# A change to a kernel

A Trainium2 kernel in raw Bass. Each change is traced through the code before it is run; then its result is given, and at the end why.

## The inputs

The reference program's inputs, by name, type and shape:

~~~text
x: float32 [6250, 64]
src: int32 [206250]
dst: int32 [206250]
edge_attr_48: float32 [206250, 48]
edge_type_3: int32 [206250]
L0_gnn_u: float32 [1, 16]
L0_gnn_W1: float32 [112, 256]
L0_gnn_b1: float32 [256]
L0_gnn_W2: float32 [256, 64]
L0_gnn_b2: float32 [64]
L1_gnn_W: float32 [128, 64]
L1_gnn_b: float32 [64]
L2_gnn_W_att: float32 [64, 512]
L2_gnn_att_src: float32 [8, 64]
L2_gnn_att_dst: float32 [8, 64]
L2_gnn_bias_att: float32 [64]
L2_gnn_W1: float32 [64, 128]
L2_gnn_b1: float32 [128]
L2_gnn_W2: float32 [128, 64]
L2_gnn_b2: float32 [64]
L2_gnn_ln1_g: float32 [64]
L2_gnn_ln1_b: float32 [64]
L2_gnn_ln2_g: float32 [64]
L2_gnn_ln2_b: float32 [64]
L3_gnn_W_rel: float32 [3, 64, 64]
L3_gnn_W_self: float32 [64, 64]
L3_gnn_b_self: float32 [64]
~~~

## The kernel

This version passes the check below. Parts that the changes do not touch are left out, as marked.

~~~python
import concourse.bass as bass
from concourse import mybir
from contextlib import ExitStack
f32, i32, bf16 = mybir.dt.float32, mybir.dt.int32, mybir.dt.bfloat16
ALU = mybir.AluOpType
ACT = mybir.ActivationFunctionType
X = mybir.AxisListType.X
P = 128
D = 64
FE = 48
HEADS = 8
HD = HEADS * D
HALF = 26
NACC = 4
JB = 7
# ... lines 16 to 34 left out
ZB = 10
LN_EPS = 1e-5
def rows_of(n):
    a = n // 16 * 16
    return [(0, a), (a, n)] if a < n else [(0, n)]
class Chain:
    KINDS = ("c", "hw", "sw") + tuple(f"side{n}{t}" for n in range(4) for t in ("", "hw"))
# ... lines 42 to 45 left out
    def prepare(self):
        used = {s[2] for s in self.steps} | ({"c", "pace"} if self.loops else set())
        self.sem = {k: self.ctx.enter_context(self.nc.semaphore(f"{self.name}_{k}")) for k in sorted(used)}
# ... lines 49 to 54 left out
    def add(self, engine, fn, kind="c", n=1, join=False):
        self.steps.append((engine, fn, kind, n, join))
    def beside(self, engine, fn, dma=0, lane=0, join=False):
        assert not self.loops
        self.steps.append((engine, fn, f"side{lane}hw" if dma else f"side{lane}", dma or 1, join))
    def run(self, engine, eng):
        run_lanes([self], engine, eng)
    def emit(self, engine, eng, i):
        total, count = self.total(), dict.fromkeys(self.KINDS, 0)
        count["c"] = 1 if self.loops else 0
        before = "c"
        for n_step, (e, fn, kind, n, join) in enumerate(self.steps):
            if e == engine:
# ... lines 68 to 74 left out
                lanes = range(4) if join is True else join or (kind[4:5] if kind.startswith("side") else ())
# ... lines 76 to 108 left out
def build(nc, x, src, dst, edge_attr, edge_type, w0a, b0a, w0b, b0b, w1, b1, watt, att_s, att_d, batt, wf1, bf1, wf2,
          bf2, g1, be1, g2, be2, w3, b3, out):
    N, E = x.shape[0], src.shape[0]
    T = -(-E // (P * 2 * HALF)) * 2 * HALF
    EP = P * T
    J = -(-(N + 1) // (P * JB)) * JB
    NP = P * J
    HI = NP // P
    TF = E // P
    REST = E - TF * P
    DUMP = NP
    TAILE = E - (P - 1) * T
    PN, TAILN = N // J, N - N // J * J
    NB = NP // BD
# ... lines 123 to 125 left out
    TW = -(-T // P)
    TU = -(-T // QUAD)
# ... lines 128 to 130 left out
    KW4 = -(-(EP // P + NP // BN) // P)
# ... lines 132 to 134 left out
    assert TF == T - 1 and 0 < REST < P and 0 < TAILE <= T and HI <= P and PN == P - 1 and 0 < TAILN < J
    def dram(name, shape, dt=f32):
        return nc.dram_tensor(name, shape, dt).ap()
    acc_d = [dram(f"acc{k}", [NP + P, D]) for k in range(NACC)]
    h1_d = dram("h1_table", [NP, D])
    srcp_d = dram("src_padded", [EP + P], i32)
    dstp_d = dram("dst_padded", [EP + P], i32)
    srct_d = dram("src_by_column", [(T + HALF) * P])
    hx_d = dram("att_row_table", [NP, ROW])
    asd_d = dram("att_logit_table", [NP, 2 * HEADS])
    y3_d = dram("relation_table", [3 * NP, D])
    run_d = dram("running_sums", [EP, D])
    attout_d = dram("att_out_table", [NP, D])
# ... lines 148 to 151 left out
    cnt_d = dram("degree", [NP])
    end_d = dram("segment_end", [NP])
    quad_d = dram("quad_sums", [KP4, BN * D])
    keep_d = dram("quad_keep", [KP4])
    row_d = dram("quad_row_of_node", [NP])
    def per_node(t):
        return t.rearrange("(p j) f -> p j f", j=J)
    def per_edge(t):
        return t[0:EP, :].rearrange("(p t) f -> p t f", t=T)
    top = ExitStack()
    with top:
        def sb(name, shape, dt=f32, ctx=top):
            return ctx.enter_context(nc.sbuf_tensor(name, shape, dt))
        def sem(name, into=None):
            if into is None:
                return top.enter_context(nc.semaphore(name))
            into.append(nc.alloc_semaphore(name))
# ... lines 169 to 173 left out
        ps = [banks[:, b, :] for b in range(8)]
# ... lines 175 to 178 left out
        src_i = sb("src_i", [P, T], i32)
        same = sb("same_dst", [P, T])
        ident = sb("ident", [P, P])
        iota = sb("iota_row", [P, P])
        part_no = sb("partition_number", [P, 1])
        linkf = sb("link_dst", [P, 1])
# ... lines 185 to 194 left out
        def normalise(ch, dst_t, src_t, tmp, relu=True, gain=None, shift=None):
# ... lines 196 to 198 left out
            ch.add(V, lambda e, i: e.tensor_reduce(st[:, :], src_t[:, :, :], X, ALU.add))
            ch.add(V, lambda e, i: e.tensor_scalar(st[:, :], st[:, :], 1.0 / D, None, ALU.mult))
            ch.add(V, lambda e, i: e.tensor_tensor(dst_t[:, :, :], src_t[:, :, :], bc(s3, full), ALU.subtract))
            ch.add(V, lambda e, i: e.tensor_tensor(tmp[:, :, :], dst_t[:, :, :], dst_t[:, :, :], ALU.mult))
            ch.add(V, lambda e, i: e.tensor_reduce(st2[:, :], tmp[:, :, :], X, ALU.add))
            ch.add(V, lambda e, i: e.tensor_scalar(st2[:, :], st2[:, :], 1.0 / D, LN_EPS, ALU.mult, ALU.add))
            ch.add("scalar", lambda e, i: e.activation(st2[:, :], st2[:, :], ACT.Sqrt))
            ch.add(V, lambda e, i: e.reciprocal(st2[:, :], st2[:, :]))
            if relu:
                ch.add(V, lambda e, i: e.scalar_tensor_tensor(dst_t[:, :, :], dst_t[:, :, :], 0.0, bc(q3, full),
                                                              ALU.max, ALU.mult))
            else:
                ch.add(V, lambda e, i: e.tensor_tensor(dst_t[:, :, :], dst_t[:, :, :], bc(q3, full), ALU.mult))
            if gain is not None:
                ch.add(V, lambda e, i: e.tensor_tensor(dst_t[:, :, :], dst_t[:, :, :],
                                                       bc(gain[:, :].unsqueeze(1), full), ALU.mult))
                ch.add(V, lambda e, i: e.tensor_tensor(dst_t[:, :, :], dst_t[:, :, :],
# ... lines 216 to 230 left out
        def two_lanes(name, make):
            out = []
            for k, (lo, n) in enumerate(((0, 4), (4, JB - 4))):
                ch = chain(f"{name}{k}", J // JB)
                make(ch, k, lo, n, ps[4 * k:4 * k + 4])
                out.append(ch)
            return tuple(out)
        def transposes(src_t, width, n, bank):
            def fn(e, i):
                for j in range(n):
                    last = e.transpose(bank[0:width, j * P:(j + 1) * P], src_t[:, j, 0:width], ident[:, :])
# ... lines 242 to 248 left out
        srcs = sb("src_ints_and_floats", [P, 2 * (T + HALF)], f32, quads)
        src0, src0f = srcs[:, 0:T + HALF].bitcast(i32), srcs[:, T + HALF:2 * (T + HALF)]
        digits = sb("dst_digits", [P, 2 * T], f32, quads)
        dlo, dhi = digits[:, 0:T], digits[:, T:2 * T]
# ... lines 253 to 259 left out
        zero = sb("zero", [P, 1024], f32, l0)
        c0 = ExitStack()
        dst_i = sb("dst_i", [P, T], i32, c0)
        dtmp = sb("dst_tmp", [P, T], i32, c0)
        edge_d = sb("edge_of_runs", [P, 3], i32, c0)
        edge_f = sb("edge_of_runs_f", [P, 3], f32, c0)
        prevf = sb("prev_f", [P, 1], f32, c0)
        def load_runs(e, tile, flat):
            body = flat[0:(P - 1) * T].rearrange("(p t) -> p t", t=T)
            d = [e.dma_start(tile[a:b, :], body[a:b, :]) for a, b in rows_of(P - 1)]
            return d + [e.dma_start(tile[P - 1:P, 0:TAILE], flat[(P - 1) * T:E].unsqueeze(0))]
        def node_rows(e, tile, flat, back=False):
            body = flat[0:PN * J, :].rearrange("(p j) f -> p j f", j=J)
            pairs = [(tile[a:b, :, :], body[a:b, :, :]) for a, b in rows_of(PN)]
            pairs.append((tile[PN:PN + 1, 0:TAILN, :], flat[PN * J:N, :].unsqueeze(0)))
            return [e.dma_start(b, a) if back else e.dma_start(a, b) for a, b in pairs]
        ch = chain("setup")
        prev_d = sb("prev_d", [P, 1], i32, c0)
        def clear_floats(e, i):
            e.memset(xs[:, :, :], 0.0)
            e.memset(ident[:, :], 0.0)
            e.memset(lower[:, :], 1.0)
            e.memset(upper[:, :], 1.0)
            return e.memset(run[1][:, :, :], 0.0)
        ch.beside("gpsimd", clear_floats, lane=2)
        def clear(e, i):
            e.memset(src_i[:, :], 0)
            e.memset(dst_i[:, :], N)
            e.memset(src0[:, :], N)
            e.memset(zero[:, :], 0.0)
            e.memset(hist[:, :], 0.0)
            e.memset(prev_d[:, :], -1)
            return e.memset(edge_d[:, :], -1)
        ch.add("vector", clear)
        def zero_table(e, flat):
            w = flat.shape[1]
# ... lines 296 to 315 stand in the diff
                    e.dma_start(srcp_d[EP:EP + P].unsqueeze(0), src_i[0:1, 0:P]),
                    e.dma_start(dstp_d[EP:EP + P].unsqueeze(1), edge_d[:, 0:1])]
        ch.beside("sync", padded_out, 4, lane=1)
        def constants(e, i):
            e.iota(iota[:, :], [[1, P]], base=0, channel_multiplier=0, allow_small_or_imprecise_dtypes=True)
            e.iota(part_no[:, :], [[0, 1]], base=0, channel_multiplier=1, allow_small_or_imprecise_dtypes=True)
            e.iota(dumprow[:, :], [[0, 1]], base=DUMP, channel_multiplier=1, allow_small_or_imprecise_dtypes=True)
            e.affine_select(out=ident[:, :], in_=ident[:, :], compare_op=ALU.not_equal, fill=1.0, base=0,
                            pattern=[[-1, P]], channel_multiplier=1)
            e.affine_select(out=lower[:, :], in_=lower[:, :], compare_op=ALU.is_gt, fill=0.0, base=0,
                            pattern=[[-1, P]], channel_multiplier=1)
            return e.affine_select(out=upper[:, :], in_=upper[:, :], compare_op=ALU.is_gt, fill=0.0, base=0,
                                   pattern=[[1, P]], channel_multiplier=-1)
        ch.beside("gpsimd", constants, lane=2)
        V = "vector"
        def same_a(e, i):
            e.tensor_tensor(same[:, 1:T], dst_i[:, 1:T], dst_i[:, 0:T - 1], ALU.is_equal)
            e.tensor_tensor(same[:, 0:1], dst_i[:, 0:1], prev_d[:, :], ALU.is_equal)
            e.tensor_copy(edge_f[:, :], edge_d[:, :])
            e.tensor_copy(src0f[:, :], src0[:, :])
            return e.tensor_scalar(dtmp[:, :], dst_i[:, :], P - 1, None, ALU.bitwise_and)
        ch.add(V, same_a)
        ch.add(V, lambda e, i: e.tensor_copy(dlo[:, :], dtmp[:, :]))
        ch.add(V, lambda e, i: e.tensor_scalar(dtmp[:, :], dst_i[:, :], 7, None, ALU.logical_shift_right))
        ch.add(V, lambda e, i: e.tensor_copy(dhi[:, :], dtmp[:, :]))
# ... lines 341 to 347 stand in the diff
        NG = len(GROUPS)
        assert NG % 2 and 2 * HS % NACC == 0
        W0 = FE + 1
        ZA = -(-J // ZB)
        ZW = [min(ZB, J - a * ZB) * W0 for a in range(ZA)]
        HAT = ps[ZA - 1][:, 448:448 + HI]
        assert ZW[-1] <= 448 and ZA == 5
        nd = ExitStack()
        both = sb("both", [P, J, D + FE], f32, nd)
        part = sb("part", [P, J, D], f32, nd)
        cum = sb("cum", [P, P], f32, nd)
        before = sb("before", [P, 1], f32, nd)
        endf = sb("end_f", [P, J], f32, nd)
        cntz = sb("counted_on_pe", [P, J], f32, nd)
        hist_t = sb("hist_by_column", [P, HI], f32, nd)
        degf = sb("deg_f", [P, J], f32, nd)
        endtile_i = sb("tiles_through_i", [P, HEADS], i32, nd)
        block1 = sb("blocks_through", [P, HEADS], f32, nd)
        NC4 = P // BN
        cnt4 = sb("quad_edges", [P, NC4], f32, nd)
        num4_i = sb("quad_pieces_i", [P, NC4], i32, nd)
        num4 = sb("quad_pieces", [P, NC4], f32, nd)
        pad4 = sb("quad_padding", [P, NC4], f32, nd)
# ... lines 371 to 385 left out
        def z_out(e, i):
            for a in range(ZA):
# ... lines 388 to 394 left out
        tail0.add("tensor", lambda e, i: e.transpose(ps[5][0:HI, 0:P], hist_t[:, :], ident[:, :]))
# ... lines 396 to 402 left out
        tail0.add("sync", lambda e, i: [e.dma_start(end_d.rearrange("(a b) -> a b", b=P), cum[0:HI, :]),
                                        e.dma_start(cnt_d.rearrange("(a b) -> a b", b=P), hist[0:HI, :])], "hw", 2)
        tail0.add("sync", lambda e, i: [e.dma_start(endf[:, :], end_d.rearrange("(p j) -> p j", j=J)),
                                        e.dma_start(degf[:, :], cnt_d.rearrange("(p j) -> p j", j=J))], "hw", 2)
# ... lines 407 to 485 left out
        def quad_turn(e, i):
            for n in range(2):
                last = e.transpose(ps[5][:, n * KW4:(n + 1) * KW4], cum4[0:KW4, n, :], ident[0:KW4, 0:KW4])
# ... lines 489 to 498 left out
        tail0.add("sync", lambda e, i: [e.dma_start(row_d.rearrange("(a b) -> a b", b=P), node4[0:HI, :]),
                                        e.dma_start(keep_d.rearrange("(a b) -> a b", b=P), keep4[0:KW4, :])], "hw", 2)
        tail0.add("sync", lambda e, i: e.dma_start(row4_f[:, :], row_d.rearrange("(p j) -> p j", j=J)), "hw")
        tail0.add(V, lambda e, i: e.tensor_scalar(row4_i[:, :], row4_f[:, :], -float(BN), None, ALU.add))
        tail0.prepare()
        with ExitStack() as ctx:
# ... lines 505 to 514 left out
            dig = [sb(f"src_digits{h}", [P, NZ, ZA + 1], f32, ctx) for h in range(2)]
# ... lines 516 to 521 left out
            TT = -(-(T + HALF) // P)
            LOOPS = T // (2 * HALF)
# ... lines 524 to 531 left out
            place0 = [borrow(0, ZA * P, bf16).rearrange("p (a c) -> p a c", c=P) for k in range(2)]
# ... lines 533 to 535 left out
            digs = borrow(1, (HH + 1) * NZ * (ZA + 1))
            dig_v = digs[:, 0:HH * NZ * (ZA + 1)].rearrange("p (h r c) -> p h r c", r=NZ, c=ZA + 1)
            dig_i = borrow(1, HH * NZ, i32).rearrange("p (h r) -> p h r", r=NZ)
            dig_p, dig_j, dig_a = (borrow(1, HH * NZ).rearrange("p (h r) -> p h r", r=NZ) for n in range(3))
            src_z = src0f[:, 0:T].rearrange("p (h r) -> p h r", r=HALF)[:, :, HS:HALF]
# ... lines 541 to 546 left out
            s_add = [sem(f"l0_acc{k}") for k in range(NACC)]
            s_init, s_tail, s_pack = sem("l0_init"), sem("l0_tail"), sem("l0_packed")
            s_away, s_gap = sem("l0_digits_negated"), sem("l0_digit_distances")
            s_srow = [sem(f"l0_src_rows_loaded{h}") for h in range(2)]
            s_turn, s_turnc, s_turnst = (sem(f"l0_{n}") for n in ("src_turned", "src_turned_copied", "src_turned_stored"))
            assert TT * P >= T + HALF > (TT - 1) * P and 12 < TT < 17 and TT * P <= HS * P
            def turned_tiles(b):
                return range(4 * b, min(4 * b + 4, TT))
            def width(c):
                return min(P, T + HALF - c * P)
            attr_v = edge_attr[0:P * TF, :].rearrange("(p t) f -> p t f", t=TF)
            with nc.Block() as block:
                @block.sync
                def _(e):
                    def load(i, h, last=False):
                        e.wait_ge(s_pack, i * 2 + h + 1)
                        t0 = (i * 2 + h) * HALF
                        if last:
                            e.dma_start(attr[h][:, HALF - 1, :], zero[:, 0:FE]).then_inc(s_tail, 16)
                            e.wait_ge(s_tail, 16)
                            e.dma_start(attr[h][0:REST, HALF - 1, :], edge_attr[P * TF:E, :]).then_inc(s_tail, 16)
                            e.wait_ge(s_tail, 32)
                            e.dma_start(attr[h][:, 0:HALF - 1, :], attr_v[:, t0:TF, :]).then_inc(s_attr[h], 16)
                        else:
                            e.dma_start(attr[h][:, :, :], attr_v[:, bass.ds(t0, HALF), :]).then_inc(s_attr[h], 16)
                    def load_rows(i, h):
                        hh = i * 2 + h
# ... lines 574 to 589 stand in the diff
                            load_rows(i + 1, h)
                    load(LOOPS - 1, 0)
                    load_rows(LOOPS - 1, 0)
                    load(LOOPS - 1, 1, last=True)
                    load_rows(LOOPS - 1, 1)
                    load_rows(LOOPS, 0)
                    tail0.run("sync", e)
                @block.tensor
                def _(e):
# ... lines 599 to 607 stand in the diff
                        for c in turned_tiles(b):
# ... lines 609 to 614 stand in the diff
                        last.then_inc(s_hist, 1)
                    with e.Fori(0, LOOPS) as i:
                        for h in range(2):
                            hh = i * 2 + h
                            e.wait_ge(s_stage, hh + 1)
                            def sums(k):
                                lo, hi = GROUPS[k]
                                e.wait_ge(s_eq, hh * NG + k + 3)
                                e.wait_ge(s_val, hh * NG + k + 2)
                                if k == 0:
                                    e.wait_ge(s_pack, hh + 3)
                                for r in range(lo, hi):
                                    o = ps[6][:, (r - lo) * D:(r - lo + 1) * D]
                                    same_src = eq[(h + k) % 2][:, r - lo, :]
                                    last = e.matmul(o[:, 0:FE + 1], same_src, pack[h][:, r, :], start=True, stop=True)
                                last.then_inc(s_sum, 1)
                            def z_add(m):
                                e.wait_ge(s_spread, hh * NZ + m + 2)
                                for a in range(ZA):
                                    for n in range(SPLITS):
                                        last = e.matmul(ps[a][:, 0:ZW[a]], place0[(h * NZ + m) % 2][:, a, :],
                                                        spread0[(h * NZ + m) % 2][n].rearrange("p b f -> p (b f)")[:, 0:ZW[a]],
                                                        start=False, stop=False)
# ... lines 638 to 644 left out
                            sums(NG - 1)
                            for m in range(NG - 1, NZ):
                                z_add(m)
                    e.wait_ge(s_hot, HH * NG + 1)
                    counts(1)
                    e.wait_ge(s_psrc, (HH + 2) * NG + 1)
                    for a in range(ZA):
                        last = e.matmul(ps[a][:, :], ident[:, :], zero[:, 0:512], start=False, stop=True)
                    last.then_inc(s_hist, 1)
                    tail0.run("tensor", e)
                @block.vector
                def _(e):
                    e.tensor_copy(ps[7][:, 0:P], iota[:, :])
                    e.memset(digs[:, HH * NZ * (ZA + 1):(HH + 1) * NZ * (ZA + 1)], 0.0)
                    e.memset(ohlo[1][:, :, :], 0.0)
                    e.memset(ohhi[1][:, :, :], 0.0)
                    e.memset(one[:, :], 1.0)
                    for h in range(2):
                        e.memset(val[h][:, :, FE + 1:D], 0.0)
                        last = e.memset(pack[h][:, :, FE:FE + 1], 1.0)
                    last.then_inc(s_init, 1)
                    e.sem_inc(s_eq, 2)
                    e.sem_inc(s_hot, 1)
                    e.sem_inc(s_left, 2)
                    e.sem_inc(s_spread, 1)
                    e.wait_ge(s_init, 1)
                    e.tensor_scalar(dig_i, src_z, 21400.0, None, ALU.mult).then_inc(s_digits, 1)
                    e.wait_ge(s_digits, 1)
                    e.tensor_scalar(dig_i, dig_i, 20, None, ALU.logical_shift_right).then_inc(s_digits, 1)
                    e.wait_ge(s_digits, 2)
                    e.tensor_copy(dig_p, dig_i).then_inc(s_digits, 1)
                    e.wait_ge(s_digits, 3)
                    e.scalar_tensor_tensor(dig_j, dig_p, -float(J), src_z, ALU.mult, ALU.add).then_inc(s_digits, 1)
                    e.wait_ge(s_digits, 4)
                    e.tensor_scalar(dig_i, dig_j, 6554.0, None, ALU.mult).then_inc(s_digits, 1)
                    e.wait_ge(s_digits, 5)
                    e.tensor_scalar(dig_i, dig_i, 16, None, ALU.logical_shift_right).then_inc(s_digits, 1)
                    e.wait_ge(s_digits, 6)
                    e.tensor_copy(dig_a, dig_i).then_inc(s_digits, 1)
                    e.tensor_scalar(dig_p, dig_p, 1.0, None, ALU.add).then_inc(s_digits, 1)
                    e.wait_ge(s_digits, 8)
                    for a in range(ZA):
                        e.scalar_tensor_tensor(dig_v[:, :, :, a], dig_a, float(a), dig_p, ALU.is_equal, ALU.mult)
                    e.scalar_tensor_tensor(dig_v[:, :, :, ZA], dig_a, -float(ZB), dig_j, ALU.mult, ALU.add)\
                     .then_inc(s_digits, 1)
                    e.wait_ge(s_digits, 9)
                    e.tensor_scalar(dig_v[:, :, :, 0:ZA].rearrange("p h r c -> p (h r) c"),
                                    dig_v[:, :, :, 0:ZA].rearrange("p h r c -> p (h r) c"), -1.0, None, ALU.add)\
                     .then_inc(s_digits, 1)
                    def rest_one(hh, h):
                        e.wait_ge(s_high, 2 * hh + 1)
                        e.wait_ge(s_spread, hh * NZ + 1)
# ... lines 697 to 701 left out
                    def spread(hh, h, m):
# ... lines 703 to 707 left out
                        e.tensor_tensor(place0[b], bc(ps[7][:, 0:P].unsqueeze(1), [P, ZA, P]),
                                        bc(dig[h][:, m, 0:ZA].unsqueeze(2), [P, ZA, P]), ALU.is_equal)
                        for n, t in enumerate((pack[h][:, HS + m, :], left0[0][:, m, :], left0[1][:, m, :])):
                            last = e.scalar_tensor_tensor(spread0[b][n], bc(ps[7][:, 0:ZB].unsqueeze(2), [P, ZB, W0]),
                                                          dig[h][:, m, ZA:ZA + 1], bc(t.unsqueeze(1), [P, ZB, W0]),
# ... lines 713 to 727 left out
                                                           accum_out=dups[h][:, r:r + 1])
                                e.tensor_tensor(eq[m][:, 0:n, :], ps[5][:, 0:n * P].rearrange("p (r j) -> p r j", j=P),
                                                bc(sfs[h][:, lo:hi].unsqueeze(2), [P, n, P]), ALU.is_equal)\
                                 .then_inc(s_eq, 1)
                                if k == 0:
                                    rest_two(hh, h)
                                if k < NG - 1:
                                    spread(hh, h, k)
                            e.wait_ge(s_eq, (hh + 1) * NG + 2)
                            e.tensor_scalar(dups[h][:, :], dups[h][:, :], 0.0, None, ALU.is_equal).then_inc(s_dup, 1)
                            e.wait_ge(s_dup, hh * 3 + 1)
                            e.scalar_tensor_tensor(tgt[:, :], sfs[h][:, :], dumprow[:, 0:1], dups[h][:, :],
                                                   ALU.subtract, ALU.mult).then_inc(s_dup, 1)
                            e.wait_ge(s_dup, hh * 3 + 2)
                            e.tensor_scalar(tgt[:, :], tgt[:, :], dumprow[:, 0:1], None, ALU.add).then_inc(s_dup, 1)
                            e.wait_ge(s_dup, hh * 3 + 3)
                            e.wait_ge(s_vfree, hh + 1)
                            e.tensor_copy(idx[h][:, 0:HS], tgt[:, :]).then_inc(s_tgt, 1)
                            for m in range(NG - 1, NZ):
                                spread(hh, h, m)
                    e.wait_ge(s_hist, 2 * LOOPS + 3)
                    e.wait_ge(s_z, HH * NZ + 2)
                    e.wait_ge(s_dig, HH + 1)
# ... lines 751 to 759 stand in the diff
                        for c in turned_tiles(b):
# ... lines 761 to 766 stand in the diff
                        for n, t in enumerate((dlo, dhi)):
                            last = e.activation(away[n][:, :], t[:, bass.ds(hh * HALF, HALF)], ACT.Copy, scale=-1.0)
                        last.then_inc(s_away, 1)
                    def hots(hh, h, k):
                        a, b = HOTG[k]
                        if k == 0:
                            e.wait_ge(s_away, hh + 1)
                            e.wait_ge(s_hist, hh + 1)
                        e.wait_ge(s_hot, hh * NG + k + 1)
                        for n, w in enumerate((P, HI)):
                            for r in range(a, b):
                                last = e.activation(gap[n][:, r - a, :], iota[:, 0:w], ACT.Square, bias=away[n][:, r:r + 1])
                        last.then_inc(s_gap, 1)
                        e.wait_ge(s_gap, hh * NG + k + 1)
                        e.activation(ohlo[h][:, a:b, :], gap[0][:, 0:b - a, :], ACT.Relu, bias=one[:, 0:1], scale=-1.0)
                        e.activation(ohhi[h][:, a:b, :], gap[1][:, 0:b - a, :], ACT.Relu, bias=one[:, 0:1], scale=-1.0)\
                         .then_inc(s_hot, 1)
                    def rows(i, h, k):
                        lo, hi = GROUPS[k]
                        if k == 0:
                            e.wait_ge(s_srow[h], (i + 1) * 16)
                        e.wait_ge(s_eq, (i * 2 + h) * NG + k + 2)
                        e.copy(ps[5][:, 0:(hi - lo) * P], srow[h][:, lo * P:hi * P]).then_inc(s_psrc, 1)
                    def digits_of(hh, h):
                        e.wait_ge(s_spread, hh * NZ + 1)
                        e.copy(dig[1 - h][:, :, :], digs[:, bass.ds((hh + 1) * NZ * (ZA + 1), NZ * (ZA + 1))]
                               .rearrange("p (r c) -> p r c", c=ZA + 1)).then_inc(s_dig, 1)
                    e.wait_ge(s_digits, 10)
                    e.copy(dig[0][:, :, :], digs[:, 0:NZ * (ZA + 1)].rearrange("p (r c) -> p r c", c=ZA + 1)).then_inc(s_dig, 1)
                    rows(0, 0, 0)
                    with e.Fori(0, LOOPS) as i:
                        for h in range(2):
# ... lines 799 to 802 left out
                            e.copy(pack[h][:, :, 0:FE], attr[h][:, :, :]).then_inc(s_pack, 1)
                            e.wait_ge(s_pack, hh + 3)
                            e.wait_ge(s_left, 2 * hh + 1)
                            e.copy(high0[0], pack[h][:, HS:HALF, :]).then_inc(s_high, 1)
                            e.wait_ge(s_left, 2 * hh + 3)
                            e.copy(high0[1], left0[0]).then_inc(s_high, 1)
                            e.wait_ge(s_vfree, hh + 1)
                            for k, (lo, hi) in enumerate(GROUPS):
                                n = hi - lo
                                if k < NG - 1:
                                    rows(i, h, k + 1)
                                else:
                                    rows(i + h, 1 - h, 0)
                                e.wait_ge(s_sum, hh * NG + k + 1 + 2 * NG + 1)
                                e.copy(val[h][:, lo:hi, 0:FE + 1],
                                       ps[6][:, 0:n * D].rearrange("p (u f) -> p u f", f=D)[:, :, 0:FE + 1])\
                                 .then_inc(s_val, 1)
                                if k == 1:
                                    digits_of(hh, h)
                                if k == 0:
                                    negated(hh)
                                hots(hh, h, k)
                    tail0.run("scalar", e)
                @block.gpsimd
# ... lines 827 to 832 stand in the diff
                        for h in range(2):
                            hh = i * 2 + h
                            e.wait_ge(s_tgt, hh + 3)
                            e.wait_ge(s_val, (hh + 1) * NG + 2)
                            for r in range(HS):
                                q, k = divmod(h * HS + r, NACC)
                                e.wait_ge(s_add[k], (i * (2 * HS // NACC) + q) * 16 + 16)
                                e.sem_inc(s_acc, 1)
                                e.indirect_dma_start(acc_d[k], bass.IndirectOffsetOnAxis(ap=idx[h][:, r:r + 1], axis=0),
                                                     val[h][:, r, :], None, compute_op=ALU.add).then_inc(s_add[k], 16)
                                if r == NACC - 1:
                                    e.sem_inc(s_vfree, 1)
                    for k in range(NACC):
                        e.wait_ge(s_add[k], 16 * (LOOPS * (2 * HS // NACC) + 1))
        src_w4, dst_w4 = srcs[:, 0:KP4].bitcast(i32), digits[:, 0:KP4].bitcast(i32)
        retired4 = []
        s_win4 = [sem(f"quad_windows{w}", retired4) for w in range(KW4 // 5)]
        with ExitStack() as ctx:
            accs = [sb("agg", [P, J, D], f32, ctx), part] + [sb(f"accumulator{k}", [P, J, D], f32, ctx) for k in range(2, NACC)]
            agg = accs[0]
            w0a_s = sb("w0a", [D + FE, 256], f32, ctx)
            w0b_s = sb("w0b", [P, 2, D], f32, ctx)
            b0a_s = sb("b0a", [P, 2], f32, ctx)
# ... lines 856 to 877 left out
            with nc.Block() as block:
                @block.sync
                def _(e):
                    for c in range(NCH):
                        for k in range(NACC):
                            e.dma_start(accs[k][:, span(c), :], per_node(acc_d[k][0:NP, :])[:, span(c), :])\
# ... lines 884 to 900 left out
                def _(e):
# ... lines 902 to 915 left out
                    def means(c):
                        e.wait_ge(s_agg[c], 16 * NACC)
                        n0 = 8 * c
                        a, cn, sc = agg[:, span(c), :], cntz[:, span(c)], st[:, span(c)]
                        for k in range(1, NACC):
# ... lines 921 to 1009 left out
                def _(e):
                    e.wait_ge(s_par, 64)
                    for c in range(NCH):
                        e.wait_ge(s_b, c + 1)
                        e.wait_ge(s_z, 8 * c + 8)
                        for k, (a, b) in enumerate(PARTS):
                            if c:
                                e.wait_ge(s_ctc, 2 * (c - 1) + k + 1)
                            for j in range(a, b):
                                last = e.transpose(ps[k][0:D + FE, (j - a) * P:(j - a + 1) * P], both[:, c * JB + j, :],
                                                   ident[:, :])
# ... lines 1021 to 1041 left out
        with ExitStack() as ctx:
# ... lines 1043 to 1099 left out
            with nc.Block() as block:
# ... lines 1101 to 1137 left out
                def _(e):
# ... lines 1139 to 1141 left out
                    e.tensor_copy(fold[0:D, :], ident[0:D, 0:D]).then_inc(s_zero, 1)
                    e.tensor_copy(fold[D:P, :], ident[D:P, D:P]).then_inc(s_zero, 1)
# ... lines 1144 to 1300 left out
                def _(e):
# ... lines 1302 to 1305 left out
                    def windows_t(w):
# ... lines 1307 to 1309 left out
                        for c in range(4):
                            last = e.transpose(ps[7][:, c * P:(c + 1) * P], w_f[:, c, :], ident[:, :])
# ... lines 1312 to 1413 left out
        with ExitStack() as ctx:
# ... lines 1415 to 1463 left out
            dcol = [sb(f"node_digit_of_column{k}", [P, 4, 4, HEADS], f32, ctx) for k in range(2)]
# ... lines 1465 to 1493 left out
            def tiles_in(w):
                return max(0, min(P, T - w * P))
            with nc.Block() as block:
# ... lines 1497 to 1532 left out
                def _(e):
# ... lines 1534 to 1541 left out
                    e.iota(dcol[0][:, :, :, :], [[1, 4], [0, 4], [0, HEADS]], base=0, channel_multiplier=0,
                           allow_small_or_imprecise_dtypes=True)
                    e.iota(dcol[1][:, :, :, :], [[0, 4], [1, 4], [0, HEADS]], base=0, channel_multiplier=0,
# ... lines 1545 to 1566 left out
                def _(e):
                    for g in range(HEADS):
                        e.transpose(ps[0][:, g * HI:(g + 1) * HI], bc(pieces[0:HI, g:g + 1], [HI, P]), ident[0:HI, 0:HI])
                    for g in range(HEADS):
                        last = e.transpose(ps[1][:, g * HI:(g + 1) * HI], bc(endtile[0:HI, g:g + 1], [HI, P]),
                                           ident[0:HI, 0:HI])
                    last.then_inc(s_thru, 1)
                    for w in range(TW):
# ... lines 1575 to 1578 left out
                        e.transpose(ps[2 + w % 2][:, 0:n], src_f[w % 2][0:n, :], ident[0:n, 0:n]).then_inc(s_st, 1)
                    e.wait_ge(s_place, 3)
                    e.transpose(ps[4][0:NL, 0:P], list_f[:, :], ident[:, :]).then_inc(s_listt, 1)
                    def turn_pair(c):
# ... lines 1583 to 1586 left out
                        for k, (a, b) in enumerate(PARTS):
                            if c:
                                e.wait_ge(s_ptc, 2 * (c - 1) + k + 1)
                            for j in range(a, b):
                                last = e.transpose(ps[k][:, (j - a) * P:(j - a + 1) * P], pair[:, c * JB + j, :], ident[:, :])
# ... lines 1592 to 1603 left out
                    def turn_h(c):
# ... lines 1605 to 1607 left out
                        for k, (a, b) in enumerate(PARTS):
                            if c:
                                e.wait_ge(s_ht, 2 * (c - 1) + k + 1)
                            for j in range(a, b):
                                last = e.transpose(ps[2 + k][0:D, (j - a) * P:(j - a + 1) * P], hs[:, c * JB + j, :], ident[:, :])
# ... lines 1613 to 1632 left out
                    for w in range(KW):
# ... lines 1634 to 1638 left out
                        for d in range(2):
                            e.transpose(ps[w % 2][:, (1 + d) * P:(2 + d) * P], digit_f[w % 2][:, d, :], ident[:, :])
                        e.transpose(ps[w % 2][:, 3 * P:4 * P], bc(blk[:, w:w + 1], [P, P]), ident[:, :]).then_inc(s_wt, 1)
                    for w in range(KW):
# ... lines 1643 to 1647 left out
                        for c in range(2):
                            last = e.transpose(ps[2 + w % 2][:, c * P:(c + 1) * P],
                                               part_w[w // 4 % 2][:, c, w % 4 * P:(w % 4 + 1) * P], ident[:, :])
# ... lines 1651 to 1725 left out
                def _(e):
# ... lines 1727 to 1746 left out
                    e.tensor_scalar(tile_i[:, :], tile_f[:, :], float(T - 1), None, ALU.min).then_inc(s_cnt, 1)
# ... lines 1748 to 1774 left out
                    e.tensor_copy(identb[:, :], ident[:, :])
                    heads = hcol[:, :, :].rearrange("p d a -> p (d a)")
                    digit = [t[:, :, :, :].rearrange("p a b h -> p (a b h)") for t in dcol]
# ... lines 1778 to 1878 left out
        with ExitStack() as ctx:
# ... lines 1880 to 1921 left out
            with nc.Block() as block:
                @block.gpsimd
                def _(e):
                    for g in range(EARLY, TU):
# ... lines 1926 to 1933 left out
                        for r in range(QUAD):
                            gather_tile(e, min(g * QUAD + r, T - 1), gathered[:, g % TRING, r, :], g % TSEMS)
# ... lines 1936 to 1992 left out
                def _(e):
# ... lines 1994 to 2027 left out
                    def turn_exps(i, u):
# ... lines 2029 to 2031 left out
                        for r in range(QUAD):
                            last = e.transpose(ps[3 + r // GROUP][:, r % GROUP * P:(r % GROUP + 1) * P],
                                               exp[u % 2][:, r, :], ident[:, :])
# ... lines 2035 to 2180 left out
        with ExitStack() as ctx:
# ... lines 2182 to 2190 left out
            typ = sb("edge_type", [P, T], i32, ctx)
# ... lines 2192 to 2197 left out
            N_TYP = 1 + 16 * (len(rows_of(P - 1)) + 1)
            with nc.Block() as block:
# ... lines 2200 to 2225 left out
                def _(e):
# ... lines 2227 to 2270 left out
                    e.scalar_tensor_tensor(src_i[:, :], typ[:, :], float(NP), src_i[:, :], ALU.mult, ALU.add)
# ... lines 2272 to 2296 left out
                def _(e):
                    for v in range(NU):
                        e.wait_ge(s_add, v + 1)
                        for d in range(UD):
                            if v:
                                e.wait_ge(s_tc, UD * (v - 1) + d + 1)
                            for hp in range(HEADS // 2):
                                a = d * HEADS + 2 * hp
                                last = e.transpose(ps[d][:, hp * BP:(hp + 1) * BP],
                                                   scaled[v % 2][0:BP, a:a + 2, :].rearrange("p a f -> p (a f)"),
                                                   ident[0:BP, 0:BP])
# ... lines 2308 to 2321 left out
        with ExitStack() as ctx:
# ... lines 2323 to 2353 left out
            with nc.Block() as block:
                @block.sync
                def _(e):
# ... lines 2357 to 2360 left out
                    for c in range(NCH):
                        e.wait_ge(s_ev, 2 * NR * (c + 1))
                        for r in range(3):
                            e.dma_start(per_node(y3_d[r * NP:(r + 1) * NP, :])[:, span(c), :], rel[c % 2][:, r, :, :])\
# ... lines 2365 to 2530 left out
                def _(e):
                    def turn_x1(c):
                        e.wait_ge(s_x1, c + 1)
                        for k, (a, b) in enumerate(PARTS):
# ... lines 2535 to 2538 left out
                            for j in range(a, b):
                                last = e.transpose(ps[k][0:D, (j - a) * P:(j - a + 1) * P], x1[:, c * JB + j, :], ident[:, :])
# ... lines 2541 to 2557 left out
                    def turn_h(c):
                        e.wait_ge(s_h, c + 1)
                        for k, (a, b) in enumerate(PARTS):
# ... lines 2561 to 2563 left out
                            for j in range(a, b):
                                last = e.transpose(ps[k][0:D, (j - a) * P:(j - a + 1) * P], hs[:, c * JB + j, :], ident[:, :])
# ... lines 2566 to 2586 left out
        with ExitStack() as ctx:
            ND = 5
            NGA = HALF - ND
            LP = T // (2 * HALF)
            NDT = 2 * LP * ND
            SLOTS = HALF + 1
            NJ = J // JB
# ... lines 2594 to 2608 left out
            col = sb("dense_columns", [P, NJ], f32, ctx)
# ... lines 2610 to 2655 left out
            with nc.Block() as block:
                @block.scalar
                def _(e):
                    def stage_index(hh, h):
                        e.copy(idx[h][:, :], src_i[:, bass.ds(hh * HALF, HALF)]).then_inc(s_idx, 1)
                    def onehots(i, h, lo, hi):
# ... lines 2662 to 2666 left out
                        for q in range(lo, hi):
# ... lines 2668 to 2670 left out
                            for k in range(a, b):
                                last = e.activation(gap[:, k - a, :], rowb[h][:, :], ACT.Square, bias=col[:, k:k + 1])
# ... lines 2673 to 2718 left out
                def _(e):
# ... lines 2720 to 2727 left out
                    def load(i, h):
                        e.dma_start(rowb[h][:, :], srct_d[bass.ds(count(i, h) * ND * P, ND * P)].partition_broadcast(P))\
                         .then_inc(s_code_row[h], 16)
# ... lines 2731 to 2734 left out
                    def load_ahead(i, h):
                        e.wait_ge(s_hot, count(i, h) * NH + NH)
                        load(i + 1, h)
                    for h in range(2):
                        load(0, h)
# ... lines 2740 to 2754 left out
                def _(e):
# ... lines 2756 to 2760 left out
                    def digits():
# ... lines 2762 to 2765 left out
                        e.tensor_scalar(typ, row, NP - 0.5, None, ALU.is_gt)
                        e.tensor_scalar(p, row, 2 * NP - 0.5, None, ALU.is_gt).then_inc(s_dig, 1)
# ... lines 2768 to 2770 left out
                        e.scalar_tensor_tensor(row, typ, -float(NP), row, ALU.mult, ALU.add).then_inc(s_dig, 1)
# ... lines 2772 to 2789 left out
                        for k in range(NJ):
                            e.tensor_scalar(col[:, k:k + 1], part_no[:, :], -1.0, -float(k * P), ALU.mult, ALU.add)\
# ... lines 2792 to 2812 left out
                    def link_and_bias():
                        e.tensor_scalar(link[:, :, :], link[:, :, :], linkf[:, 0:1], None, ALU.is_equal)
# ... lines 2815 to 2884 left out
                def _(e):
# ... lines 2886 to 2888 left out
                    for a, b in CB:
                        last = e.transpose(ps[4][0:b - a, a:a + P], dig[:, 4, a:b], ident[:, :])
# ... lines 2891 to 2905 left out
                    def turn_rows(i, h, k):
# ... lines 2907 to 2909 left out
                        for m in range(lo, hi):
                            last = e.matmul(bank_t(k)[:, (m - lo) * P:(m - lo + 1) * P], hrow[:, m, :], ident[:, :], start=True,
# ... lines 2912 to 2942 left out
        with ExitStack() as ctx:
# ... lines 2944 to 2951 left out
            with nc.Block() as block:
# ... lines 2953 to 2980 left out
                def _(e):
                    body = out[0:PN * J, :].rearrange("(p j) f -> p j f", j=J)
                    stores = 0
                    for c in range(NCH):
                        e.wait_ge(s_done, c + 1)
                        for a, b in rows_of(PN):
# ... lines 2987 to 2989 left out
                        if lo < hi:
                            e.dma_start(out[PN * J + lo:PN * J + hi, :].unsqueeze(0), res[PN:PN + 1, lo:hi, :]).then_inc(s_out, 16)
# ... lines 2992 to 2996 left out
def kernel(**inputs):
# ... lines 2998 to 3003 left out
    given = {
        "x": g["x"], "src": g["src"], "dst": g["dst"], "edge_attr": g["edge_attr_48"], "edge_type": g["edge_type_3"],
        "w0a": g["L0_gnn_W1"], "b0a": g["L0_gnn_b1"].reshape(2, 128).T, "w0b": g["L0_gnn_W2"], "b0b": g["L0_gnn_b2"],
# ... lines 3007 to 3011 left out
        "w3": _np.concatenate([w_rel[0].T, w_rel[1].T, w_rel[2].T, g["L3_gnn_W_self"].T], axis=1),
# ... lines 3013 to 3015 left out
    for name, a in given.items():
        a = _np.ascontiguousarray(a)
        arrays[f"in_{name}"] = a
        args.append(nc.dram_tensor(f"in_{name}", a.shape, mybir.dt.from_np(a.dtype), kind="ExternalInput").ap())
    args.append(nc.dram_tensor("out", g["x"].shape, f32, kind="ExternalOutput").ap())
# ... lines 3021 to 3023 left out
~~~

## The check

Each version is built for the chip and then run in the instruction-level simulator with its race detector on. The run must end, and the outputs must be finite and agree with the reference within bounds. A version can fail by a data race, a semaphore race, a deadlock, NaN or inf, wrong values, a read of memory that it has not written, or a refusal by the build. The simulator fills memory that was never written with NaN and refuses most reads of bytes that still belong to an earlier tile.

## Change 1, to the kernel above

~~~diff
--- before.py
+++ after.py
@@ -296,20 +296,22 @@
             return [e.dma_start(flat[:, c:min(c + 1024, w)], zero[:, 0:min(1024, w - c)]) for c in range(0, w, 1024)]
         def zero_accumulators(e, i):
             return sum((zero_table(e, acc_d[k].rearrange("(p a) f -> p (a f)", p=P)) for k in range(NACC)), [])
-        ch.beside("scalar", zero_accumulators, NACC * -(-((NP + P) * D // P) // 1024))
         def loads(e, i):
             a = node_rows(e, xs, x) + load_runs(e, src_i, src) + load_runs(e, dst_i, dst)
             a.append(e.dma_start(src0[:, 0:TF], src[0:P * TF].rearrange("(p t) -> p t", t=TF)))
-            col = src.unsqueeze(1)
+            runs = dst[0:(P - 1) * T].rearrange("(p t) -> p t", t=T)
+            col, dcol = src.unsqueeze(1), dst.unsqueeze(1)
             with nc.allow_non_contiguous_dma(reason="one column of indices"):
                 a.append(e.dma_start(src0[0:REST, TF:T], col[P * TF:E, :]))
+                a.append(e.dma_start(edge_d[0:P - 1, 1:2], runs[:, T - 1:T]))
+                a.append(e.dma_start(prev_d[1:P, :], runs[:, T - 1:T]))
+                a.append(e.dma_start(edge_d[0:P - 2, 2:3], runs[1:P - 1, 0:1]))
+                a.append(e.dma_start(edge_d[P - 2:P - 1, 2:3], dcol[(P - 1) * T:(P - 1) * T + 1, :]))
             return a
-        n_loads = len(rows_of(PN)) + 1 + 2 * (len(rows_of(P - 1)) + 1) + 2
+        n_loads = len(rows_of(PN)) + 1 + 2 * (len(rows_of(P - 1)) + 1) + 6
         ch.add("sync", loads, "hw", n_loads, join=(2,))
-        def edges_in(e, i):
-            return [e.dma_start(edge_d[:, 1:2], dst_i[:, T - 1:T]), e.dma_start(edge_d[0:P - 1, 2:3], dst_i[1:P, 0:1]),
-                    e.dma_start(prev_d[1:P, :], dst_i[0:P - 1, T - 1:T])]
-        ch.add("sync", edges_in, "hw", 3)
+        n_zeroed = NACC * -(-((NP + P) * D // P) // 1024)
+        ch.beside("scalar", zero_accumulators, n_zeroed)
         def padded_out(e, i):
             return [e.dma_start(srcp_d[0:EP].rearrange("(p t) -> p t", t=T), src_i[:, :]),
                     e.dma_start(dstp_d[0:EP].rearrange("(p t) -> p t", t=T), dst_i[:, :]),
@@ -341,7 +343,7 @@
         ch.add(V, lambda e, i: e.tensor_tensor(prevf[:, :], edge_f[:, 1:2], edge_f[:, 2:3], ALU.is_equal))
         ch.add(V, lambda e, i: e.scalar_tensor_tensor(linkf[:, :], edge_f[:, 1:2], 1.0, prevf[:, :], ALU.add,
                                                       ALU.mult))
-        ch.add(V, lambda e, i: e.tensor_scalar(linkf[:, :], linkf[:, :], -1.0, None, ALU.add), join=True)
+        ch.add(V, lambda e, i: e.tensor_scalar(linkf[:, :], linkf[:, :], -1.0, None, ALU.add), join=(2,))
         stage(ch)
         c0.close()
         GROUPS = [(r, min(r + 4, HS)) for r in range(0, HS, 4)]
@@ -574,16 +576,17 @@
                         e.wait_ge(s_psrc, hh * NG + NG)
                         e.dma_start(srow[h][:, :], srct_d[bass.ds(hh * HALF * P, HS * P)].partition_broadcast(P))\
                          .then_inc(s_srow[h], 16)
-                    load(0, 0)
-                    load(0, 1)
                     for b in range(-(-TT // 4)):
                         e.wait_ge(s_turnc, b + 1)
                         for c in turned_tiles(b):
                             e.dma_start(srct_d[c * P * P:(c * P + width(c)) * P].rearrange("(t p) -> t p", p=P),
                                         srow[1][0:width(c), c * P:(c + 1) * P]).then_inc(s_turnst, 16)
+                    load(0, 0)
+                    load(0, 1)
                     e.wait_ge(s_turnst, 16 * TT)
                     load_rows(0, 0)
                     load_rows(0, 1)
+                    e.wait_ge(ch.sem["side1hw"], 16 * 4)
                     with e.Fori(0, LOOPS - 2) as i:
                         for h in range(2):
                             load(i + 1, h)
@@ -599,9 +602,6 @@
                     e.sem_inc(s_sum, 2 * NG + 1)
                     e.sem_inc(s_z, 2)
                     e.sem_inc(s_hist, 1)
-                    e.wait_ge(s_init, 1)
-                    for a in range(ZA):
-                        e.matmul(ps[a][:, :], ident[:, :], zero[:, 0:512], start=True, stop=False)
                     for b in range(-(-TT // 4)):
                         if b > 1:
                             e.wait_ge(s_turnc, b - 1)
@@ -609,6 +609,9 @@
                             last = e.transpose(ps[5 + b % 2][0:width(c), c % 4 * P:(c % 4 + 1) * P],
                                                src0f[:, c * P:c * P + width(c)], ident[:, :])
                         last.then_inc(s_turn, 1)
+                    e.wait_ge(s_init, 1)
+                    for a in range(ZA):
+                        e.matmul(ps[a][:, :], ident[:, :], zero[:, 0:512], start=True, stop=False)
                     def counts(h):
                         for r in range(HALF):
                             last = e.matmul(HAT, ohlo[h][:, r, :], ohhi[h][:, r, :], start=False, stop=False)
@@ -751,9 +754,7 @@
                     tail0.run("vector", e)
                 @block.scalar
                 def _(e):
-                    e.wait_ge(s_init, 1)
                     e.sem_inc(s_val, 2)
-                    e.sem_inc(s_pack, 2)
                     e.copy(sfs[0][:, :], src0f[:, 0:HS]).then_inc(s_stage, 1)
                     for b in range(-(-TT // 4)):
                         e.wait_ge(s_turn, b + 1)
@@ -761,6 +762,8 @@
                             last = e.copy(srow[1][0:width(c), c * P:(c + 1) * P],
                                           ps[5 + b % 2][0:width(c), c % 4 * P:(c % 4 + 1) * P])
                         last.then_inc(s_turnc, 1)
+                    e.wait_ge(s_init, 1)
+                    e.sem_inc(s_pack, 2)
                     e.sem_inc(s_psrc, 2 * NG)
                     def negated(hh):
                         e.wait_ge(s_hot, hh * NG + 1)
@@ -827,6 +830,7 @@
                 def _(e):
                     e.sem_inc(s_vfree, 1)
                     e.sem_inc(s_tgt, 2)
+                    e.wait_ge(ch.sem["side0hw"], 16 * n_zeroed)
                     for k in range(NACC):
                         e.dma_start(acc_d[k][0:1, :], zero[0:1, 0:D]).then_inc(s_add[k], 16)
                     with e.Fori(0, LOOPS) as i:
~~~

### Trace

1. The hunks in diff order.
 - Setup: `zero_accumulators` (scalar, lane 0) moves after `loads`. `edges_in` goes, and four DRAM-to-SBUF DMAs for `edge_d` and `prev_d` join `loads`. `n_loads` ends in 6, and `n_zeroed` is named.
 - `linkf` step: `join=True` becomes `join=(2,)`.
 - Sync: `load(0, 0)` and `load(0, 1)` move behind the stores into `srct_d`; a wait on `side1hw` for 64 is added before the loop.
 - Tensor: the `s_init` wait and the matmuls that zero `ps[0]` to `ps[4]` move behind the transposes into `ps[5]`/`ps[6]`.
 - Scalar: the `s_init` wait and `sem_inc(s_pack, 2)` move behind the turned copies.
 - Gpsimd: a wait on `side0hw` for 16 * `n_zeroed` is added before the `acc_d` row writes.

2. DMA count of `loads`. `rows_of(127)` is [(0,112),(112,127)], so `node_rows` gives 3. Each `load_runs` gives 3, so 6. `src0` gives 2, and the new ones 4, in all 15. The formula gives 2+1+2*3+6 = 15, so the wait matches the increments.

3. Shapes and values of the new loads. `runs` is [127, T].
 - `edge_d[0:127, 1:2]` takes [127,1].
 - `prev_d[1:128]` takes [127,1].
 - `edge_d[0:126, 2:3]` takes `runs[1:127, 0:1]`, 126 rows.
 - `edge_d[126, 2]` takes `dst[127*T]`, which exists because `0 < TAILE`.

 All are int32, and the DRAM strides sit inside `allow_non_contiguous_dma`.

 Does partition 127 change? Formerly column 1 held `dst_i[127, T-1]`, and column 2 kept -1. Now both hold -1, so `is_equal` gives 1. Then `(e1 + 1) * 1` is 0, and adding -1 gives -1. The old path gave (value+1)*0 - 1 = -1. The value of `linkf` is unchanged.

4. Order of those loads. `clear` memsets `edge_d` and `prev_d` to -1 and is the chain step before `loads`; `same_a` on vector is the step after. The DMAs no longer read `dst_i`, so they need no order against `load_runs`, and their destination bytes are disjoint. `padded_out` reads only column 0 of `edge_d`, which only `clear` writes.

5. What does the narrower join leave in flight? Lane 2 is still joined, so `ident`, `iota`, `lower` and `upper` are ready. Lane 0 leaves DMAs that read `zero` and write `acc_d`; lane 1 leaves four DMAs that read `src_i`, `dst_i` and `edge_d` and write `srcp_d` and `dstp_d`.

6. Lane 0. The first printed writer of `acc_d` afterwards is gpsimd's `e.dma_start(acc_d[k][0:1, :], zero[0:1, 0:D])`, now behind the wait for 16 * `n_zeroed`. The scatters are on the same engine, behind `s_add`. The Trainium skill's DMA page says only the full completion count means all data landed, and the wait asks for that full count. `zero` is only read in this block (tensor, sync, gpsimd), so its late readers conflict with nothing printed.

7. Lane 1 holds the sharper question: `c0.close()` frees `dst_i` and `edge_d` while DMAs may still read them. Which new tile takes the bytes, and who writes it first? With 12 < TT < 17, T+26 lies in 1537..2048, so T is between 1560 and 1976 in steps of 52. `c0` is two T*4 tiles and small ones, about 12.5 to 15.9 KB. The next printed tile is `both`, [P, J, 112] in f32. `ZA == 5` puts J in 41..50, and J is a multiple of 7: 42 gives 18816 bytes, 49 gives 21952. If freed space is handed out from its base, `both` covers all of `c0`, and `part` starts beyond it.

8. Is `both` written before the sync wait has ordered it? No printed line of the layer-0 block writes it by name. If it is first used by the `tail0` steps, the order is:
 - sync waits for `side1hw` 64, then issues `load(1, 0)`;
 - that feeds `s_attr`, then scalar's `pack`, then `sums` and the later halves;
 - vector reaches `tail0` only after `s_hist` and `s_z` reach their final counts.

 That closes the order for `both`.

 Does `borrow` carve from `both`? Vector writes `digs` and `place0` before anything depends on that wait. The backing of `borrow` is in lines left out. Index 1 alone needs, with LOOPS 30, HH 60 and NZ 10, digs 61*10*6*4 = 14640 plus four times 2400, or 24240 bytes. That exceeds `both` at either J. So index 1 is not `both` alone; index 0 cannot be settled from the print.

9. Readers of `srcp_d` and `dstp_d`: the printed layer-0 block has none. Sync's `tail0.run` follows the wait, and later stages follow the block.

10. The semaphores. `ch.sem["side0hw"]` and `["side1hw"]` exist, since `beside` makes the kinds `side0hw` and `side1hw`, and `prepare` creates a semaphore for each used kind. `padded_out` declares 4 DMAs, so 64 is the full count. Whether `stage(ch)` releases or clears these semaphores is in left-out lines. A reuse would make the waits unsound, but nothing printed shows one.

11. Deadlock over the reorder.
 - Tensor's transposes need only `src0f` and `ident`. Batches 0 and 1 go freely, and batch 2 waits for `s_turnc` 1.
 - Scalar answers each `s_turn`; batch 3 waits for `s_turnc` 2. Nothing there needs sync or `s_init`.
 - Sync waits for `s_turnc` 1 to 4 and stores TT pieces. `load(0, 0)` then needs `s_pack` 1, which scalar gives after the turned copies and `s_init`.
 - Vector raises `s_init` with no earlier wait.
 - `load_rows(0, 0)` and `(0, 1)` need `s_psrc` NG and 2*NG, which scalar adds right after.

 No cycle appears. The `side0hw` and `side1hw` increments come from work issued in the preceding stage.

12. Did the early `s_init` wait protect something now exposed? Scalar's moved code reads `src0f`, `ps[5]` and `ps[6]` and writes `sfs[0]` and `srow[1]`; vector's opening writes `ps[7]`, `digs`, `ohlo`, `ohhi`, `one`, `val` and `pack`. These are disjoint by name. `s_val` now rises by 2 sooner. However, `sums` also needs `s_pack` 3, after `s_init`. The scatters need `s_val` at NG+2, which scalar reaches later still.

13. PSUM. The transposes use banks 5 and 6, the zeroing matmuls banks 0 to 4. These are different banks, so the `start=True` matmuls clear nothing the transposes hold. The Trainium skill's PSUM page says `first_mm` clears only its own bank on the quadrants written. `counts` and `z_add` are issued after the zeroing on the same engine, and matmuls complete in program order by that page. `s_hist` still follows in the right place.

14. `srow[1]` serves as scratch. Sync stores from it, waits for `s_turnst` 16*TT, then `load_rows(0, 1)` overwrites it. Moving the `attr` loads between does not touch it, and the wait stands before both row loads.

15. Weighing. No fault follows from the printed lines. The riskiest new access is `padded_out` still reading `dst_i` after `c0` is freed; the line that closes it is `e.wait_ge(ch.sem["side1hw"], 16 * 4)`, provided the overlay is `both` and it is first written in `tail0`. A data race through `borrow`, then a recycled semaphore, are the residual risks. The forecast is a pass.

Verdict before the run: it passes the check (chance of passing: 71 in 100).

### Result

The version failed with a data race.

~~~text
RaceCondition: Single-core race (core 0)
WRITE(both) without proper synchronization with prior op READ(dst_i) that updates setup_side1hw to 32, but this WRITE only waited on setup_side1hw >= 0. The prior op is SDMA packets on HWDGE queue of SP (qSPDynamicHW) engines 0,1,2,3,4,5,6,7,8,9,10,11,12,13,14,15 (#16 on engine 0).
Prior Instruction I-71 :  SP DMACopy out=[dt.int32@dst_padded_set:[[1612, 128], [1, 1612]]] in=[dt.int32@dst_i_set:[[1612, 128], [1, 1612]]] queue=qSPDynamicHW mode=Copy oob_is_err=True cce_op=AluOpType.bypass single_packet=False ant_dge_precooked=True  update:S[setup_side1hw]+=16
Current Instruction I-883 : DVE TensorScalarPtr wait:S[l0_digits]>=8 out=[dt.float32@both_set+392:[[5488, 128], [6, 496]]] in=[dt.float32@both_set+4904:[[5488, 128], [1, 496]], 0, dt.float32@both_set+3912:[[5488, 128], [1, 496]]] op0=AluOpType.is_equal reverse0=False op1=AluOpType.mult reverse1=False apply_transpose=False is_tensor_scalar_addr=False is_scalar_tensor_tensor=True is_tensor_tensor_scan=False negate_second_output=False 
~~~

## Trying a fix

The prior operation is the second DMA of `padded_out`: it reads `dst_i` and brings `setup_side1hw` to 32. The current one is vector's first `dig_v` write, at `both` element 392, with only `s_digits` 8 waited for. `both` has 5488 elements; the 496 columns fit HH 62 and NZ 8, so `digs` spans 392 to 3416 and reaches bytes freed by `c0.close()`. Changing `join=True` to `join=(2,)` set it off, and only sync gained the wait for 64. Vector needs the same full count, which also covers the later read of `edge_d`. Before the first `dig_i` write, it covers the digit work and, through `s_digits` 10, scalar's loop. The `digs` memset before it starts at 3368, likely beyond `c0`'s small tiles.

~~~diff
--- before.py
+++ after.py
@@ -672,4 +672,5 @@
                     e.sem_inc(s_spread, 1)
                     e.wait_ge(s_init, 1)
+                    e.wait_ge(ch.sem["side1hw"], 16 * 4)
                     e.tensor_scalar(dig_i, src_z, 21400.0, None, ALU.mult).then_inc(s_digits, 1)
                     e.wait_ge(s_digits, 1)
~~~

Vector now waits for all four `padded_out` DMAs before the digit writes, and scalar follows through `s_digits` 10. The DMAs belong to the preceding stage and need nothing more from vector, so no deadlock arises; no bytes are added. The remaining risk is a write to borrowed bytes before this wait, by vector's opening or scalar's turned copies, or a lane 0 fault still hidden. The recounted layout makes the former unlikely, so a pass is expected. Chance of passing: 85 in 100.

The patched version passed the check.

The run confirms that the added wait closes the reported race and that no other fault showed in the check; the patched version was not run on a chip. The patch cures the fault. It gives up the overlap of lane 1 with vector's digit work and with all that follows that work, vector's loop and scalar's included. By the message, `e.wait_ge(s_digits, 8)` marks a later place for the wait. The small tiles of `c0` end below element 3368.

## Why change 1 failed

Bytes freed while a DMA still reads them may be written by an engine such as vector only behind that DMA's completion, on the path of every engine that writes them. The Trainium skill's overview page gives the ground: each engine has its own instruction stream, synchronized only through semaphores. Before the change, the full join of the `linkf` step finished lane 1 ahead of `c0.close()`. A chip could store overwritten indices in `dst_padded`; not run.

The trace in hindsight. Step 8 went wrong. It asked the right question, whether `borrow` carves from `both`, then dismissed it for index 1 with "LOOPS 30, HH 60 and NZ 10", giving 24240 bytes. No printed line gives NZ 10.

The printed asserts exclude it. `12 < TT` and `TT * P <= HS * P` make HS at least 13, `2 * HS % NACC == 0` makes it even, and `NG % 2` leaves 18 or 20 (26 would empty the digits). NZ is thus 8 or 6. At HH 60 and NZ 8 these borrows come to 61*8*6*4 + 4*60*8*4 = 19392 bytes, inside the 21952 of J = 49. The message's sizes, J 49 and HH 62, give 20032, behind the 392 elements before `digs`.

The step had already noted that vector writes `digs` before anything depends on sync's wait; that alone should have kept the race open. Step 12's "disjoint by name" is weak support, since `borrow` makes names alias, but the patched version keeps the moved `s_init` wait and passes. Step 15 named the right access and listed `borrow` as a risk; what fails is its proviso that `both` is first written in `tail0`.

To carry over. When a join before a freed buffer is replaced by a wait on one engine, find every engine whose first write can land in the reused bytes, borrowed views included, and check that each is ordered after the DMAs' completion, by that wait or by one of its own.
